# A change to a kernel

A Trainium2 kernel in raw Bass. Each change is traced through the code before it is run; then its result is given, and at the end why.

## The inputs

From the reference program:

~~~python
kernel_name = 'mk_xattn_seq_d2_seqx_r4_f3f353'
~~~

The reference program's inputs, by name, type and shape:

~~~text
x: float32 [8, 100, 512]
ctx_2048: float32 [8, 361, 512]
L0_xattn_w_q: float32 [512, 512]
L0_xattn_w_k: float32 [512, 512]
L0_xattn_w_v: float32 [512, 512]
L0_xattn_w_o: float32 [512, 512]
L0_xattn_alpha: float32 []
L1_xattn_ln1_scale: float32 [512]
L1_xattn_ln1_offset: float32 [512]
L1_xattn_wq1: float32 [512, 2048]
L1_xattn_bq1: float32 [2048]
L1_xattn_wk1: float32 [512, 2048]
L1_xattn_bk1: float32 [2048]
L1_xattn_wv1: float32 [512, 2048]
L1_xattn_bv1: float32 [2048]
L1_xattn_wo1: float32 [2048, 512]
L1_xattn_bo1: float32 [512]
L1_xattn_bias_k1: float32 [1, 1, 16, 128]
L1_xattn_bias_v1: float32 [1, 1, 16, 128]
L1_xattn_ln2_scale: float32 [512]
L1_xattn_ln2_offset: float32 [512]
L1_xattn_wq2: float32 [512, 2048]
L1_xattn_bq2: float32 [2048]
L1_xattn_wk2: float32 [512, 2048]
L1_xattn_bk2: float32 [2048]
L1_xattn_wv2: float32 [512, 2048]
L1_xattn_bv2: float32 [2048]
L1_xattn_wo2: float32 [2048, 512]
L1_xattn_bo2: float32 [512]
L1_xattn_bias_k2: float32 [1, 1, 16, 128]
L1_xattn_bias_v2: float32 [1, 1, 16, 128]
L1_xattn_ln_mlp_scale: float32 [512]
L1_xattn_ln_mlp_offset: float32 [512]
L1_xattn_w_fc1: float32 [512, 2048]
L1_xattn_b_fc1: float32 [2048]
L1_xattn_w_fc2: float32 [2048, 512]
L1_xattn_b_fc2: float32 [512]
~~~

## The kernel

This version passes the check below. Parts that the changes do not touch are left out, as marked.

~~~python
from contextlib import ExitStack
import numpy as np
import concourse.bass as bass
from concourse import mybir
F32 = mybir.dt.float32
F32R = mybir.dt.float32r
ACT = mybir.ActivationFunctionType
ALU = mybir.AluOpType
AX_X = mybir.AxisListType.X
P = 128
B, L, D = 8, 100, 512
S = 361
T = S + 1
H = 16
DC = D // P
HALVES = 2
NB = B // HALVES
N = NB * L
# ... lines 19 to 21 left out
LAYERS = 2
PAIRS = H // 2
STEPS = 2 * NB
# ... lines 25 to 28 left out
BQ, BK, BV, BIAS_K = range(4)
Y_BANKS = (0, 1, 0, 1, 0, 1, 2, 0)
WQ, WK, WV, WO = range(4)
SCALE_COL, OFFSET_COL, RES_COL = range(3)
def build(nc, xT_d, ctxT_d, ctx_d, l0w_d, alpha_d, pair_w_d, cols_d, rows_d, norm_d, mlp_w_d, mlp_b_d, out_d):
    with ExitStack() as ctx:
# ... lines 35 to 48 left out
        cols = sb("cols", [P, 4, LAYERS * H])
        bq_c, bk_c, bv_c = (sb(n, [P, 2]) for n in ("bq_c", "bk_c", "bv_c"))
        mlp_b = sb("mlp_b", [P, FB])
        mlp_b_c = sb("mlp_b_c", [P, 2])
        xT = sb("xT", [P, DC, N])
# ... lines 54 to 81 left out
        pT_hi, pT_lo = split("pT", [P, 3, 2, L])
# ... lines 83 to 85 left out
        vb_rows = sb("vb_rows", [1, 2, 2 * P])
        dv = sb("dv", [1, 2 * P])
        dv_hi, dv_lo = split("dvs", [1, 2 * P])
        psum = ctx.enter_context(nc.psum_tensor("psum", [P, 8, 512], F32))
        bank = [psum[:, j, :] for j in range(8)]
        K_BANK, S_BANK, PT_BANK, U_BANK, R_BANK = 0, 1, 2, 3, 5
        def sems(names):
            return [sem(n) for n in names.split()]
        const_ready, const0, x_ready = sems("const_ready const0 x_ready")
        x_ld, alpha_ld, cols_ld, ct_ld, cr_clear = sems("x_ld alpha_ld cols_ld ct_ld cr_clear")
        cr_ld = sem("cr_ld")
        l0w_ld = [sem(f"l0w_ld{j}") for j in range(4)]
# ... lines 98 to 104 stand in the diff
        wq_hi_s, wk_hi_s, wv_hi_s, wo_hi_s = sems("wq_hi_s wk_hi_s wv_hi_s wo_hi_s")
        wq_done, wk_done, wv_done, wo_done = sems("wq_done wk_done wv_done wo_done")
        vb_ld, dv_s, dv_hi_s, dv_lo_s = sems("vb_ld dv_s dv_hi_s dv_lo_s")
        bq_ready, bk_ready, bv_ready, kcol_hi, kcol_lo = sems("bq_ready bk_ready bv_ready kcol_hi kcol_lo")
        q_mm, q_hi_s, q_lo_s, k_mm, k_hi_s, k_lo_s = sems("q_mm q_hi_s q_lo_s k_mm k_hi_s k_lo_s")
        s_mm, s_max, s_neg, s_exp, s_rcp, s_norm = sems("s_mm s_max s_neg s_exp s_rcp s_norm")
        pt_mm, pt_hi_s, pt_lo_s, pb_s, u_mm, u_hi_s, u_lo_s = sems("pt_mm pt_hi_s pt_lo_s pb_s u_mm u_hi_s u_lo_s")
        o_mm, o_hi_s, o_lo_s, y_mm, y_add = sems("o_mm o_hi_s o_lo_s y_mm y_add")
        mstage_ld = [sem(f"mstage_ld{j}") for j in range(2)]
        mw_hi_s, w1_ready, w2_ready, mlp_b_ready = sems("mw_hi_s w1_ready w2_ready mlp_b_ready")
        g_mm, g_gelu, g_hi_s, g_lo_s, m_mm, m_add = sems("g_mm g_gelu g_hi_s g_lo_s m_mm m_add")
        landed = sem("landed")
        def wait(eng, s, base, local, first):
            if first and local <= 0:
                return
            eng.wait_ge(s, base + local)
        def chunk(ap, c):
# ... lines 122 to 127 stand in the diff
            body(0, True, False)
            with eng.Fori(1, PAIRS - 1) as pair:
                body(pair, False, False)
            body(PAIRS - 1, False, True)
        def x_is(half, blocks):
            return half * 4 + (blocks + 1)
        def steps_before(sb_, i, first):
            return (sb_, i, first) if i >= 0 else (sb_ - STEPS, i + STEPS, False)
        block = ctx.enter_context(nc.Block())
        @block.sync
        def _(sp):
            sp.dma_start(alpha_col[:, :], alpha_d.partition_broadcast(P)).then_inc(alpha_ld, 16)
            sp.dma_start(cols[:, :, :], cols_d).then_inc(cols_ld, 16)
            sp.dma_start(mlp_b[:, :], mlp_b_d).then_inc(landed, 16)
            with sp.Fori(0, HALVES) as half:
                sp.wait_ge(x_ready, x_is(half, 0))
                for b in range(NB):
                    if b >= 1:
                        sp.wait_ge(ct_lo_s, half * NB + b)
                    sp.dma_start(ct_stage[:, :, :], ctxT_d[bass.ds(half * NB + b, 1)].rearrange("o p c s -> (o p) c s"))\
                      .then_inc(ct_ld, 16)
                    if b >= 1:
                        sp.wait_ge(cr_lo_s, half * NB + b)
                    else:
                        sp.wait_ge(cr_clear, half + 1)
                    rows = ctx_d[bass.ds(half * NB + b, 1)].rearrange("o s d -> (o s) d")
                    sp.dma_start(cr_stage[1:CH, 0, :], rows[0:CH - 1, :]).then_inc(cr_ld, 16)
                    sp.dma_start(cr_stage[0:CH, 1, :], rows[CH - 1:2 * CH - 1, :]).then_inc(cr_ld, 16)
                    sp.dma_start(cr_stage[0:CH - 1, 2, :], rows[2 * CH - 1:S, :]).then_inc(cr_ld, 16)
                    if b == 0:
                        sp.wait_ge(landed, half * (16 * DC) + 16)
                        sp.dma_start(xT[:, :, :], xT_d[bass.ds(half, 1)].rearrange("o p c n -> (o p) c n")).then_inc(x_ld, 16)
                with sp.Fori(0, LAYERS) as l:
                    ph = half * LAYERS + l
                    sp.wait_ge(x_ready, half * 4 + l + 2)
                    sp.dma_start(norm_p[:, :, :], norm_d[bass.ds(l, 1)].rearrange("o p c k -> (o p) c k"))\
                      .then_inc(norm_ld, 16)
                    pg = ph * PAIRS
                    def load(slot, w, pair):
                        sp.dma_start(stage[slot][:, :, :],
                                     pair_w_d[bass.ds((l * PAIRS + pair) * 4 + w, 1)].rearrange("o p u n -> (o p) u n"))\
                          .then_inc(stage_ld[slot], 16)
                    def load_wo(pair):
                        sp.wait_ge(wv_done, (pg + pair) * 2 + 2)
                        load(0, WO, pair)
                        if not isinstance(pair, int) or pair > 0:
                            sp.wait_ge(dv_s, pg + pair)
                        sp.dma_start(vb_rows[:, :, :], rows_d[bass.ds(l * PAIRS + pair, 1)]).then_inc(vb_ld, 16)
                    load(1, WQ, 0)
                    sp.wait_ge(wq_done, pg * 2 + 2)
                    load(1, WK, 0)
                    def load_pair(pair, first, last):
                        if not first:
                            load_wo(pair - 1)
# ... lines 182 to 192 stand in the diff
                sp.dma_start(norm_p[:, :, :], norm_d[LAYERS]).then_inc(norm_ld, 16)
                def load_mlp(pair, first, last):
                    for u in range(2):
                        wait(sp, w2_ready, half * FB + pair * 2, u - 1, first)
                        sp.dma_start(stage[u][:, :, :],
                                     mlp_w_d[bass.ds(pair * 2 + u, 1)].rearrange("o p m n -> (o p) m n"))\
                          .then_inc(mstage_ld[u], 16)
                pairs(sp, load_mlp)
                for m in range(DC):
                    sp.wait_ge(m_add, half * FB * DC + (DC * (FB - 1) + m + 1))
                    sp.dma_start(out_d[bass.ds(half, 1), :, m, :].rearrange("o p n -> (o p) n"), xT[:, m, :])\
                      .then_inc(landed, 16)
            sp.wait_ge(landed, (HALVES * DC + 1) * 16)
        @block.gpsimd
        def _(pool):
            def copy(out, in_):
                return nc.gpsimd.tensor_tensor(out, in_, zero_col[0:in_.shape[0], :].broadcast_to(tuple(in_.shape)), ALU.add)
# ... lines 210 to 217 left out
            with pool.Fori(0, HALVES) as half:
# ... lines 219 to 224 left out
                with pool.Fori(0, LAYERS) as l:
                    ph = half * LAYERS + l
                    pool.wait_ge(x_ready, half * 4 + l + 2)
                    pg = ph * PAIRS
# ... lines 229 to 233 left out
                    def split_wq(pair, first):
                        pool.wait_ge(stage_ld[1], (pg + pair) * 32 + 16)
                        for u in range(2):
                            wait(pool, q_mm, (pg + pair) * 2, u - 1, first)
                            split_one(wq_hi[:, u, :], wq_lo[:, u, :], 1, u, wq_hi_s, wq_done, pair)
                    def split_wk(pair, first):
                        pool.wait_ge(stage_ld[1], (pg + pair) * 32 + 32)
                        for u in range(2):
                            wait(pool, k_mm, (pg + pair) * STEPS, u - 1, first)
                            split_one(wk_hi[:, u, :], wk_lo[:, u, :], 1, u, wk_hi_s, wk_done, pair)
                    def split_wv(pair, first):
                        pool.wait_ge(stage_ld[0], (pg + pair) * 32 + 16)
                        for u in range(2):
                            wait(pool, o_mm, (pg + pair) * 2, u - 1, first)
                            split_one(wv_hi[:, u, :], wv_lo[:, u, :], 0, u, wv_hi_s, wv_done, pair)
                    def split_wo(pair, u, first):
                        if u == 0:
                            pool.wait_ge(stage_ld[0], (pg + pair) * 32 + 32)
                        wait(pool, y_mm, (pg + pair) * 8, 4 * u, first)
                        split_one(wo_hi[:, :], wo_lo[:, :], 0, u, wo_hi_s, wo_done, pair)
                    def bias_rows(pair):
                        pool.wait_ge(vb_ld, (pg + pair) * 16 + 16)
                        nc.gpsimd.tensor_tensor(dv[:, :], vb_rows[:, 1, :], vb_rows[:, 0, :], ALU.subtract)\
                          .then_inc(dv_s, 1)
                        pool.wait_ge(dv_s, pg + pair + 1)
                        copy(dv_hi[:, :], dv[:, :]).then_inc(dv_hi_s, 1)
# ... lines 260 to 286 stand in the diff
                    for u in range(2):
                        pool.wait_ge(mstage_ld[u], half * (PAIRS * 16) + (pair * 16 + 16))
                        wait(pool, g_mm, fb, u - 1, first)
                        copy(wk_hi[:, u, :], stage[u][:, 0, :]).then_inc(mw_hi_s, 1)
                        pool.wait_ge(mw_hi_s, fb * 2 + (2 * u + 1))
                        nc.gpsimd.tensor_tensor(wk_lo[:, u, :], stage[u][:, 0, :], wk_hi[:, u, :].bitcast(F32),
                                                ALU.subtract).then_inc(w1_ready, 1)
                        if first and u == 0:
                            pool.wait_ge(n_lo, half * 6 + 6)
                        wait(pool, m_mm, fb * DC, (u - 1) * DC, first)
                        copy(w2_hi[:, u, :], stage[u][:, 1, :]).then_inc(mw_hi_s, 1)
                        pool.wait_ge(mw_hi_s, fb * 2 + (2 * u + 2))
# ... lines 299 to 302 left out
        def _(pe):
# ... lines 304 to 311 left out
            def single_head(half):
# ... lines 313 to 334 left out
                for b in range(NB):
# ... lines 336 to 338 left out
                    mm.then_inc(lp_mm, 1)
                    if b + 1 < NB:
                        scores0(b + 1)
                    pe.wait_ge(lp_lo, half * NB + (b + 1))
                    pe.wait_ge(cr_lo_s, half * NB + (b + 1))
                    if b >= 1:
                        pe.wait_ge(lu_lo, half * NB + b)
# ... lines 346 to 350 left out
                    mm.then_inc(lu_mm, 1)
                pe.wait_ge(lu_lo, half * NB + NB)
                for m in range(DC):
                    product(bank[m][:, 0:N], lambda c: chunk(vo_hi[:, c, :], m), lambda c: chunk(vo_lo[:, c, :], m),
                            lambda c: h_hi[:, c, :], lambda c: h_lo[:, c, :]).then_inc(ld_mm, 1)
            def norm_sums(k2):
                for n in range(2):
                    for c in range(DC):
                        mm = pe.matmul(bank[n][:, 0:NQ], mean_w[:, :], xT[:, c, piece(n)], start=(c == 0),
# ... lines 360 to 367 left out
            def layer(half, l):
                ph = half * LAYERS + l
# ... lines 370 to 372 left out
                def queries(pair2, u, r):
                    pe.wait_ge(wq_done, pair2 + (u + 1))
                    product(bank[R_BANK + r][:, 0:N], lambda c: chunk(wq_hi[:, u, :], c), lambda c: chunk(wq_lo[:, u, :], c),
                            lambda c: h_hi[:, c, :], lambda c: h_lo[:, c, :]).then_inc(q_mm, 1)
                def prob_rows(st, i, first):
                    pe.wait_ge(s_norm, st + (i + 1))
                    wait(pe, pt_lo_s, st, i, first)
                    for t, (t0, rows) in enumerate(CHUNKS):
                        mm = pe.transpose(bank[PT_BANK][0:rows, t * L:(t + 1) * L], prob[0:L, t0:t0 + rows],
                                          ident[0:L, 0:L])
                    mm.then_inc(pt_mm, 1)
                def attend(st, b, first):
                    pe.wait_ge(pt_lo_s, st + (2 * b + 2))
                    for m in range(DC):
                        if m % 2 == 0:
                            wait(pe, u_lo_s, st, 2 * b - 1 + m // 2, first)
                        out = bank[U_BANK + m // 2][:, (m % 2) * 2 * L:(m % 2 + 1) * 2 * L]
                        for t, (_, rows) in enumerate(CHUNKS):
                            mm = mm3(out, chunk(r_hi[0:rows, 3 * b + t, :], m), chunk(r_lo[0:rows, 3 * b + t, :], m),
                                     pT_hi[0:rows, t, :, :], pT_lo[0:rows, t, :, :], start=(t == 0), stop=(t == 2))
                        if m % 2 == 1:
                            mm.then_inc(u_mm, 1)
                def outputs(pg):
                    pe.wait_ge(u_lo_s, pg * STEPS)
                    pe.wait_ge(dv_lo_s, pg)
                    pe.wait_ge(pb_s, pg * NB)
                    for u in range(2):
                        pe.wait_ge(wv_done, pg * 2 - 1 + u)
                        out = bank[R_BANK + 1 + u][:, 0:N]
                        for c in range(DC):
                            mm3(out, chunk(wv_hi[:, u, :], c), chunk(wv_lo[:, u, :], c), u_hi[:, c, u, :], u_lo[:, c, u, :],
# ... lines 404 to 423 stand in the diff
                        if b == 0:
                            pe.wait_ge(wk_done, pg * 2 + (u + 1))
# ... lines 426 to 456 stand in the diff
                    if b == 0:
                        pe.wait_ge(kcol_lo, pg * 2 + (u + 1))
                        pe.wait_ge(q_lo_s, pg * 2 + (u + 1))
# ... lines 460 to 474 stand in the diff
                pe.wait_ge(n_lo, half * 6 + 6)
                def hidden(fb, u, first):
                    pe.wait_ge(w1_ready, fb + (u + 1))
                    wait(pe, g_gelu, fb, u - 1, first)
                    product(bank[u % 2][:, 0:N], lambda c: chunk(wk_hi[:, u % 2, :], c),
                            lambda c: chunk(wk_lo[:, u % 2, :], c), lambda c: h_hi[:, c, :], lambda c: h_lo[:, c, :])\
                        .then_inc(g_mm, 1)
                def mlp_steps(pair, first, last):
                    fb = half * FB + pair * 2
                    for u in range(2):
                        if not (last and u == 1):
# ... lines 486 to 488 left out
                        for m in range(DC):
                            wait(pe, m_add, fb * DC, (u - 1) * DC + m + 1, first)
# ... lines 491 to 494 left out
            with pe.Fori(0, HALVES) as half:
                pe.wait_ge(x_ready, x_is(half, 0))
                single_head(half)
                with pe.Fori(0, LAYERS) as l:
# ... lines 499 to 501 left out
        def _(act):
            def copy(out, in_):
                return nc.scalar.activation(out, in_, ACT.Copy)
            def single_head(half):
                for j in range(4):
                    act.dma_start(l0w[j][:, :, :], l0w_d[j]).then_inc(l0w_ld[j], 16)
                for b in range(NB):
# ... lines 509 to 512 left out
                    if b == 0:
                        act.wait_ge(x_ld, half * 16 + 16)
                        copy(h_hi[:, :, :], xT[:, :, :]).then_inc(x_hi_s, 1)
# ... lines 516 to 527 left out
                for b in range(NB):
                    act.wait_ge(lp_mm, half * NB + (b + 1))
                    copy(p0_hi[0:CH, :, :].rearrange("p t q -> p (t q)"), bank[6][0:CH, 0:3 * L]).then_inc(lp_hi, 1)
                    if b + 1 < NB:
                        exp0(b + 1)
                    act.wait_ge(lu_mm, half * NB + (b + 1))
                    copy(h_hi[:, :, batch(b)], bank[7][:, 0:DC * L].rearrange("p (m q) -> p m q", q=L)).then_inc(lu_hi, 1)
# ... lines 535 to 545 left out
            def layer(half, l):
                ph = half * LAYERS + l
                norm_act(half * 6 + l * 2)
                act.wait_ge(n_lo, half * 6 + l * 2 + 2)
                def exps(st, i, first):
                    act.wait_ge(s_neg, st + (i + 1))
                    wait(act, pt_mm, st, i, first)
# ... lines 553 to 555 left out
                def prob_hi(pg, i, first):
                    b, u = divmod(i, 2)
                    act.wait_ge(pt_mm, pg * STEPS + (i + 1))
                    if u == 0:
                        wait(act, pb_s, pg * NB, b, first)
                    copy(pT_hi[0:CH, :, u, :], bank[PT_BANK][0:CH, 0:3 * L].rearrange("p (t q) -> p t q", q=L))\
                        .then_inc(pt_hi_s, 1)
                def attended_hi(st, b):
                    for a in range(2):
                        act.wait_ge(u_mm, st + (2 * b + a + 1))
                        copy(u_hi[:, 2 * a:2 * a + 2, :, batch(b)],
                             bank[U_BANK + a][:, 0:4 * L].rearrange("p (m u q) -> p m u q", u=2, q=L)).then_inc(u_hi_s, 1)
                def outputs_hi(pg, u):
                    act.wait_ge(o_mm, pg * 2 - 1 + u)
                    if u == 0:
                        act.wait_ge(bv_ready, pg)
                    else:
                        act.wait_ge(y_mm, pg * 8 - 4)
                    nc.scalar.activation(o_hi[:, :], bank[R_BANK + 1 + u][:, 0:N], ACT.Identity,
                                         bias=bv_c[:, u:u + 1]).then_inc(o_hi_s, 1)
                def q_hi_of(pg, u, r):
                    act.wait_ge(q_mm, pg * 2 + (u + 1))
                    if u == 0:
                        act.wait_ge(bq_ready, pg + 1)
                    nc.scalar.activation(q_hi[:, u, :], bank[R_BANK + r][:, 0:N], ACT.Identity,
                                         bias=bq_c[:, u:u + 1]).then_inc(q_hi_s, 1)
                def pair_steps(pair, first, last):
                    pg = ph * PAIRS + pair
                    st = pg * STEPS
                    for i in range(STEPS):
                        u = i % 2
                        act.wait_ge(k_mm, st + (i + 1))
                        if i == 0:
                            act.wait_ge(bk_ready, pg + 1)
# ... lines 590 to 620 stand in the diff
                norm_act(half * 6 + 4)
                act.wait_ge(n_lo, half * 6 + 6)
                def mlp_act(pair, first, last):
                    fb = half * FB + pair * 2
                    for u in range(2):
                        act.wait_ge(g_mm, fb + (u + 1))
                        act.wait_ge(mlp_b_ready, fb + (u + 1))
                        wait(act, g_lo_s, fb, u - 1, first)
                        nc.scalar.activation(gelu[:, u, :], bank[u][:, 0:N], ACT.Gelu, bias=mlp_b_c[:, u:u + 1])\
                          .then_inc(g_gelu, 1)
                        act.wait_ge(g_gelu, fb + (u + 1))
                        wait(act, m_mm, fb * DC, DC * (u - 1), first)
# ... lines 633 to 635 left out
            with act.Fori(0, HALVES) as half:
                act.wait_ge(x_ready, x_is(half, 0))
                single_head(half)
                with act.Fori(0, LAYERS) as l:
# ... lines 640 to 642 left out
        def _(dve):
# ... lines 644 to 646 left out
            def low_biased(out, value, bias, hi):
                return nc.vector.scalar_tensor_tensor(out=out, in0=value, scalar=bias, in1=hi.bitcast(F32), op0=ALU.add,
# ... lines 649 to 651 left out
            def maxima(st, scores, scale, mm, max_s, neg_s, count):
# ... lines 653 to 655 left out
                nc.vector.tensor_scalar(st[:, 1:2], st[:, 0:1], -scale, None, ALU.mult).then_inc(neg_s, 1)
            def normalise(st, p, exp_s, rcp_s, norm_s, count):
# ... lines 658 to 660 left out
                nc.vector.tensor_scalar(p, p, st[:, 3:4], None, ALU.mult).then_inc(norm_s, 1)
            def single_head(half):
                nc.vector.memset(cr_stage[:, :, :], 0.0).then_inc(cr_clear, 1)
                nc.vector.memset(prob0[:, 0:1], 0.0)
                for b in range(NB):
# ... lines 666 to 668 left out
                    if b == 0:
                        dve.wait_ge(x_hi_s, half + 1)
                        low(h_lo[:, :, :], xT[:, :, :], h_hi[:, :, :]).then_inc(x_lo_s, 1)
# ... lines 672 to 681 left out
                    maxima(st, bank[4 + b % 2][0:L, 1:T], FULL_SCALE, ls_mm, ls_max, ls_neg, count)
                    normalise(st, prob0[0:L, 1:T], ls_exp, ls_rcp, ls_norm, count)
                softmax0(0)
                for b in range(NB):
                    dve.wait_ge(lp_hi, half * NB + (b + 1))
                    low(p0_lo[0:CH, :, :].rearrange("p t q -> p (t q)"), bank[6][0:CH, 0:3 * L],
                        p0_hi[0:CH, :, :].rearrange("p t q -> p (t q)")).then_inc(lp_lo, 1)
                    if b + 1 < NB:
                        softmax0(b + 1)
                    dve.wait_ge(lu_hi, half * NB + (b + 1))
                    low(h_lo[:, :, batch(b)], bank[7][:, 0:DC * L].rearrange("p (m q) -> p m q", q=L),
                        h_hi[:, :, batch(b)]).then_inc(lu_lo, 1)
# ... lines 694 to 701 stand in the diff
                    dve.wait_ge(n_mean, k2 + n + 1)
                    mean = bank[n][:, 0:NQ].unsqueeze(1).broadcast_to((P, DC, NQ))
                    nc.vector.tensor_tensor(cen[:, n, :, :], xT[:, :, piece(n)], mean, sub).then_inc(n_cen, 1)
                dve.wait_ge(norm_ld, norms * 16 + 16)
                dve.wait_ge(n_cen, k2 + 2)
                for c in range(DC):
                    r = nc.vector.tensor_scalar(xT[:, c, :], xT[:, c, :], norm_p[:, c, RES_COL:RES_COL + 1], None,
                                                ALU.add)
                r.then_inc(n_res, 1)
                for n in range(2):
                    dve.wait_ge(n_sd, k2 + n + 1)
                    nc.vector.reciprocal(rstd[:, n, :], rstd[:, n, :]).then_inc(n_rstd, 1)
                    dve.wait_ge(n_rstd, k2 + n + 1)
                    r = rstd[:, n, :].unsqueeze(1).broadcast_to((P, DC, NQ))
                    nc.vector.tensor_tensor(cen[:, n, :, :], cen[:, n, :, :], r, ALU.mult).then_inc(n_scaled, 1)
                    dve.wait_ge(n_scaled, k2 + n + 1)
                    for c in range(DC):
                        f = nc.vector.tensor_scalar(cen[:, n, c, :], cen[:, n, c, :],
                                                    norm_p[:, c, SCALE_COL:SCALE_COL + 1],
                                                    norm_p[:, c, OFFSET_COL:OFFSET_COL + 1], ALU.mult, ALU.add)
# ... lines 722 to 725 left out
            def layer(half, l):
                ph = half * LAYERS + l
                norm_dve(half * 6 + l * 2, half * 3 + l)
                def column(out, kind, pair, ready, n=2, u=0):
                    src = cols[:, kind, bass.ds(l * H + (pair * 2 + u), n)]
                    return nc.vector.tensor_scalar(out, src, 0.0, None, ALU.add).then_inc(ready, 1)
                def queries_lo(pg, u, r):
                    dve.wait_ge(q_hi_s, pg * 2 + (u + 1))
                    low_biased(q_lo[:, u, :], bank[R_BANK + r][:, 0:N], bq_c[:, u:u + 1], q_hi[:, u, :]).then_inc(q_lo_s, 1)
                def softmax(st, i):
                    maxima(stats[0:L, i % 2, :], bank[S_BANK][0:L, 0:T], HEAD_SCALE, s_mm, s_max, s_neg, st + (i + 1))
                    normalise(stats[0:L, i % 2, :], prob[0:L, :], s_exp, s_rcp, s_norm, st + (i + 1))
                def prob_lo(pg, i):
                    b, u = divmod(i, 2)
                    dve.wait_ge(pt_hi_s, pg * STEPS + (i + 1))
                    low(pT_lo[0:CH, :, u, :], bank[PT_BANK][0:CH, 0:3 * L].rearrange("p (t q) -> p t q", q=L),
                        pT_hi[0:CH, :, u, :]).then_inc(pt_lo_s, 1)
                    if u == 1:
                        dve.wait_ge(pt_lo_s, pg * STEPS + (i + 1))
                        nc.vector.tensor_copy(pb_hi[0:1, :, batch(b)], pT_hi[0:1, 0, :, :].bitcast(F32))
                        nc.vector.tensor_copy(pb_lo[0:1, :, batch(b)], pT_lo[0:1, 0, :, :].bitcast(F32)).then_inc(pb_s, 1)
                def attended_lo(st, b):
                    for a in range(2):
                        dve.wait_ge(u_hi_s, st + (2 * b + a + 1))
                        low(u_lo[:, 2 * a:2 * a + 2, :, batch(b)],
                            bank[U_BANK + a][:, 0:4 * L].rearrange("p (m u q) -> p m u q", u=2, q=L),
                            u_hi[:, 2 * a:2 * a + 2, :, batch(b)]).then_inc(u_lo_s, 1)
                def outputs_lo(pg, u):
                    dve.wait_ge(o_hi_s, pg * 2 - 1 + u)
                    low_biased(o_lo[:, :], bank[R_BANK + 1 + u][:, 0:N], bv_c[:, u:u + 1], o_hi[:, :]).then_inc(o_lo_s, 1)
                def add_pieces(pg, u):
                    for m in range(DC):
                        y = u * DC + m
                        dve.wait_ge(y_mm, pg * 8 + (y - 7))
                        nc.vector.tensor_tensor(xT[:, m, :], bank[R_BANK + Y_BANKS[y]][:, 0:N], xT[:, m, :], ALU.add)\
                          .then_inc(y_add, 1)
                def pair_steps(pair, first, last):
                    pg = ph * PAIRS + pair
                    st = pg * STEPS
                    for i in range(STEPS):
                        u = i % 2
                        dve.wait_ge(k_hi_s, st + (i + 1))
                        low_biased(k_lo[:, u, 1:T], bank[K_BANK][:, 1:T], bk_c[:, u:u + 1], k_hi[:, u, 1:T])\
                            .then_inc(k_lo_s, 1)
                        if i < 2:
                            column(k_hi[:, u, 0:1], BIAS_K, pair, kcol_hi, 1, u)
                            dve.wait_ge(kcol_hi, pg * 2 + (u + 1))
                            low(k_lo[:, u, 0:1], cols[:, BIAS_K, bass.ds(l * H + (pair * 2 + u), 1)], k_hi[:, u, 0:1])\
                                .then_inc(kcol_lo, 1)
# ... lines 775 to 825 stand in the diff
                def bias(f, u):
                    nc.vector.tensor_scalar(mlp_b_c[:, u:u + 1], mlp_b[:, bass.ds(f, 1)], 0.0, None, ALU.add)\
                      .then_inc(mlp_b_ready, 1)
                def gate_lo(fb, u):
                    dve.wait_ge(g_hi_s, fb + (u + 1))
                    low(g_lo[:, u % 2, :], gelu[:, u % 2, :], g_hi[:, u % 2, :]).then_inc(g_lo_s, 1)
                def mlp_dve(pair, first, last):
                    fb = half * FB + pair * 2
                    for u in range(2):
                        if not last:
                            bias(pair * 2 + (u + 2), u)
                        if not (last and u == 1):
                            gate_lo(fb, u + 1)
                        for m in range(DC):
                            dve.wait_ge(m_mm, fb * DC + (u * DC + m + 1))
                            nc.vector.tensor_tensor(xT[:, m, :], bank[2 + m][:, 0:N], xT[:, m, :], ALU.add)\
# ... lines 842 to 854 left out
            with dve.Fori(0, HALVES) as half:
                single_head(half)
                with dve.Fori(0, LAYERS) as l:
                    layer(half, l)
                mlp_block(half)
def kernel(**inputs):
# ... lines 861 to 866 left out
    def head_cols(m):
        return rows(np.moveaxis(m.reshape(D, H, P), 1, 0)).reshape(H, P, D)
    def both(name):
        return np.stack([a[f"L1_xattn_{name}1"], a[f"L1_xattn_{name}2"]])
    def layer_w(i):
        w = {n: a[f"L1_xattn_{n}{i}"] for n in ("wq", "wk", "wv", "wo")}
        m = np.stack([head_cols(w["wq"]), head_cols(w["wk"]), head_cols(w["wv"]), w["wo"].reshape(H, P, D)])
        return m.reshape(4, PAIRS, 2, P, D).transpose(1, 0, 3, 2, 4)
    def norm_cols(*names):
        return np.stack([a[f"L1_xattn_{n}"].reshape(DC, P).T for n in names], 2)
    arrays = {
        "xT": rows(a["x"].reshape(HALVES, N, D).transpose(0, 2, 1)),
# ... lines 879 to 883 left out
        "pair_w": np.concatenate([layer_w(1), layer_w(2)]).reshape(LAYERS * PAIRS * 4, P, 2, D),
        "cols": np.stack([both(n).reshape(LAYERS * H, P).T for n in ("bq", "bk", "bv", "bias_k")], 1),
        "v_rows": np.stack([both("bv").reshape(LAYERS * PAIRS, 2 * P), both("bias_v").reshape(LAYERS * PAIRS, 2 * P)], 1),
# ... lines 887 to 900 left out
~~~

## The check

Each version is built for the chip and then run in the instruction-level simulator with its race detector on. The run must end, and the outputs must be finite and agree with the reference within bounds. A version can fail by a data race, a semaphore race, a deadlock, NaN or inf, wrong values, a read of memory that it has not written, or a refusal by the build. The simulator fills memory that was never written with NaN and refuses most reads of bytes that still belong to an earlier tile.

## Change 1, to the kernel above

~~~diff
--- before.py
+++ after.py
@@ -98,7 +98,7 @@
         x_hi_s, x_lo_s, ct_hi_s, ct_lo_s, cr_hi_s, cr_lo_s = sems("x_hi_s x_lo_s ct_hi_s ct_lo_s cr_hi_s cr_lo_s")
         lw_mm, lw_hi, lw_lo, lq_mm, lq_hi, lq_lo = sems("lw_mm lw_hi lw_lo lq_mm lq_hi lq_lo")
         ls_mm, ls_max, ls_neg, ls_exp, ls_rcp, ls_norm = sems("ls_mm ls_max ls_neg ls_exp ls_rcp ls_norm")
-        lp_mm, lp_hi, lp_lo, lu_mm, lu_hi, lu_lo, ld_mm, ld_add = sems("lp_mm lp_hi lp_lo lu_mm lu_hi lu_lo ld_mm ld_add")
+        lp_mm, lp_hi, lp_lo, lu_mm, lu_hi, lu_lo, ld_mm = sems("lp_mm lp_hi lp_lo lu_mm lu_hi lu_lo ld_mm")
         norm_ld, n_mean, n_cen, n_sq, n_var, n_sd, n_rstd, n_scaled, n_full, n_hi, n_lo, n_res = sems(
             "norm_ld n_mean n_cen n_sq n_var n_sd n_rstd n_scaled n_full n_hi n_lo n_res")
         stage_ld = [sem(f"stage_ld{j}") for j in range(2)]
@@ -122,6 +122,8 @@
             return ap[:, c * P:(c + 1) * P]
         def piece(n):
             return slice(n * NQ, (n + 1) * NQ)
+        def added(half, l):
+            return half * (DC + LAYERS * PAIRS * 8) + l * (PAIRS * 8) + DC
         def batch(b):
             return slice(b * L, (b + 1) * L)
         def pairs(eng, body):
@@ -182,11 +184,11 @@
                         if not last:
                             sp.wait_ge(wk_done, (pg + pair) * 2 + 2)
                             load(1, WQ, pair + 1)
-                        wait(sp, wo_done, (pg + pair) * 2, 0, first)
-                        load(0, WV, pair)
                         if not last:
                             sp.wait_ge(wq_done, (pg + pair) * 2 + 4)
                             load(1, WK, pair + 1)
+                        wait(sp, wo_done, (pg + pair) * 2, 0, first)
+                        load(0, WV, pair)
                     pairs(sp, load_pair)
                     load_wo(PAIRS - 1)
                 sp.wait_ge(x_ready, x_is(half, 3))
@@ -260,27 +262,27 @@
                         pool.wait_ge(dv_hi_s, pg + pair + 1)
                         nc.gpsimd.tensor_tensor(dv_lo[:, :], dv[:, :], dv_hi[:, :].bitcast(F32), ALU.subtract)\
                           .then_inc(dv_lo_s, 1)
-                    def values_side(pair, first):
-                        split_wo(pair, 0, first)
-                        bias_rows(pair)
-                        split_wo(pair, 1, False)
+                    def split_pair(pair, first, last):
+                        if not first:
+                            split_wo(pair - 1, 0, isinstance(pair, int) and pair == 1)
+                            bias_rows(pair - 1)
+                        if not last:
+                            split_wq(pair + 1, False)
+                        if not first:
+                            split_wo(pair - 1, 1, False)
+                        if not last:
+                            split_wk(pair + 1, False)
+                        split_wv(pair, first)
                     split_wq(0, True)
                     split_wk(0, True)
-                    split_wq(1, False)
-                    split_wv(0, True)
-                    split_wk(1, False)
-                    values_side(0, True)
-                    split_wq(2, False)
-                    split_wv(1, False)
-                    split_wk(2, False)
+                    split_pair(0, True, False)
+                    split_pair(1, False, False)
                     with pool.Fori(2, PAIRS - 1) as pair:
-                        values_side(pair - 1, False)
-                        split_wq(pair + 1, False)
-                        split_wv(pair, False)
-                        split_wk(pair + 1, False)
-                    values_side(PAIRS - 2, False)
-                    split_wv(PAIRS - 1, False)
-                    values_side(PAIRS - 1, False)
+                        split_pair(pair, False, False)
+                    split_pair(PAIRS - 1, False, True)
+                    split_wo(PAIRS - 1, 0, False)
+                    bias_rows(PAIRS - 1)
+                    split_wo(PAIRS - 1, 1, False)
                 pool.wait_ge(x_ready, x_is(half, 3))
                 def split_mlp(pair, first, last):
                     fb = half * FB + pair * 2
@@ -404,20 +406,20 @@
                                 start=(c == 0), stop=False)
                         mm3(out, dv_hi[0:1, u * P:(u + 1) * P], dv_lo[0:1, u * P:(u + 1) * P], pb_hi[0:1, u, :],
                             pb_lo[0:1, u, :], start=False, stop=True).then_inc(o_mm, 1)
-                def project(pg, u):
+                def project(pg, ya, u):
                     pe.wait_ge(o_lo_s, pg * 2 - 1 + u)
                     pe.wait_ge(wo_done, pg * 2 - 1 + u)
                     for m in range(DC):
                         y = u * DC + m
                         before = {2: 0, 3: 1, 4: 2, 5: 3, 7: 4}.get(y)
                         if before is not None:
-                            pe.wait_ge(y_add, pg * 8 + (before - 7))
+                            pe.wait_ge(y_add, ya + (before + 1))
                         mm3(bank[R_BANK + Y_BANKS[y]][:, 0:N], chunk(wo_hi, m), chunk(wo_lo, m), o_hi[:, :], o_lo[:, :])\
                             .then_inc(y_mm, 1)
                 def pair_steps(pair, first, last):
                     pg = ph * PAIRS + pair
                     st = pg * STEPS
-                    before = None if first else pg - 1
+                    ya = added(half, l) + (pair - 1) * 8
                     for i in range(STEPS):
                         b, u = divmod(i, 2)
                         ctx_b = slice(b * T, (b + 1) * T)
@@ -426,31 +428,29 @@
                         wait(pe, k_lo_s, st, i, first)
                         product(bank[K_BANK][:, 0:T], lambda c: chunk(wk_hi[:, u, :], c), lambda c: chunk(wk_lo[:, u, :], c),
                                 lambda c: c_hi[:, c, ctx_b], lambda c: c_lo[:, c, ctx_b]).then_inc(k_mm, 1)
+                        if i == 0:
+                            if not first:
+                                attend((pg - 1) * STEPS, 2, False)
+                                pe.wait_ge(y_add, ya)
+                            queries(pg * 2, 0, 1)
+                        if i == 1:
+                            queries(pg * 2, 1, 0)
+                        if i == 2 and not first:
+                            attend((pg - 1) * STEPS, 3, False)
+                        if i == 3 and not first:
+                            outputs(pg)
+                        if i == 4 or i == 6:
+                            attend(st, i // 2 - 2, first)
+                        if i == 5 and not first:
+                            project(pg, ya, 0)
+                        if i == 7 and not first:
+                            project(pg, ya, 1)
+                        if not first or i >= 2:
+                            prob_rows(*steps_before(st, i - 2, first))
                         if i >= 1:
                             scores_at(pg, i - 1, first)
                         elif not first:
-                            scores_at(before, STEPS - 1, False)
-                        if i % 2 == 1:
-                            if i >= 3:
-                                attend(st, (i - 3) // 2, first)
-                            elif not first:
-                                attend(before * STEPS, NB - 1, False)
-                        if i == 0:
-                            queries(pg * 2, 1, 0)
-                        if i == 2 and not first:
-                            outputs(pg)
-                        if i == 4 and not first:
-                            project(pg, 0)
-                        if i == 6 and not first:
-                            project(pg, 1)
-                        if i == 7 and not last:
-                            if not first:
-                                pe.wait_ge(y_add, pg * 8)
-                            queries(pg * 2 + 2, 0, 1)
-                        if i >= 1:
-                            prob_rows(st, i - 1, first)
-                        elif not first:
-                            prob_rows(before * STEPS, STEPS - 1, False)
+                            scores_at(pg - 1, STEPS - 1, False)
                 def scores_at(pg, i, first):
                     b, u = divmod(i, 2)
                     pe.wait_ge(k_lo_s, pg * STEPS + (i + 1))
@@ -460,15 +460,18 @@
                     wait(pe, s_exp, pg * STEPS, i, first)
                     mm3(bank[S_BANK][0:L, 0:T], q_hi[:, u, batch(b)], q_lo[:, u, batch(b)],
                         k_hi[:, u, :], k_lo[:, u, :]).then_inc(s_mm, 1)
-                queries(ph * H, 0, 1)
                 pairs(pe, pair_steps)
                 end = ph * PAIRS + (PAIRS - 1)
+                ya = added(half, l) + (PAIRS - 1) * 8
+                attend(end * STEPS, 2, False)
+                prob_rows(end * STEPS, STEPS - 2, False)
                 scores_at(end, STEPS - 1, False)
                 prob_rows(end * STEPS, STEPS - 1, False)
-                attend(end * STEPS, NB - 1, False)
+                attend(end * STEPS, 3, False)
+                pe.wait_ge(y_add, ya)
                 outputs(end + 1)
-                project(end + 1, 0)
-                project(end + 1, 1)
+                project(end + 1, ya, 0)
+                project(end + 1, ya, 1)
             def mlp_block(half):
                 pe.wait_ge(x_ready, x_is(half, 3))
                 norm_sums(half * 6 + 4)
@@ -590,31 +593,33 @@
                         wait(act, s_mm, st, i - 1, first)
                         nc.scalar.activation(k_hi[:, u, 1:T], bank[K_BANK][:, 1:T], ACT.Identity,
                                              bias=bk_c[:, u:u + 1]).then_inc(k_hi_s, 1)
+                        if i == 0:
+                            if not first:
+                                attended_hi((pg - 1) * STEPS, 2)
+                            q_hi_of(pg, 0, 1)
+                        if i == 1:
+                            q_hi_of(pg, 1, 0)
+                        if i == 2 and not first:
+                            attended_hi((pg - 1) * STEPS, 3)
+                        if i == 3 and not first:
+                            outputs_hi(pg, 0)
+                        if i == 4 or i == 6:
+                            attended_hi(st, i // 2 - 2)
+                        if i == 5 and not first:
+                            outputs_hi(pg, 1)
+                        if i >= 2:
+                            prob_hi(pg, i - 2, first)
+                        elif not first:
+                            prob_hi(pg - 1, STEPS + i - 2, False)
                         if not first or i >= 1:
                             exps(*steps_before(st, i - 1, first))
-                        if i % 2 == 1:
-                            if i >= 3:
-                                attended_hi(st, (i - 3) // 2)
-                            elif not first:
-                                attended_hi((pg - 1) * STEPS, NB - 1)
-                        if i == 0:
-                            q_hi_of(pg, 1, 0)
-                        if i == 2 and not first:
-                            outputs_hi(pg, 0)
-                        if i == 4 and not first:
-                            outputs_hi(pg, 1)
-                        if i == 7 and not last:
-                            q_hi_of(pg + 1, 0, 1)
-                        if i >= 1:
-                            prob_hi(pg, i - 1, first)
-                        elif not first:
-                            prob_hi(pg - 1, STEPS - 1, False)
-                q_hi_of(ph * PAIRS, 0, 1)
                 pairs(act, pair_steps)
                 end = ph * PAIRS + (PAIRS - 1)
+                attended_hi(end * STEPS, 2)
+                prob_hi(end, STEPS - 2, False)
                 exps(end * STEPS, STEPS - 1, False)
                 prob_hi(end, STEPS - 1, False)
-                attended_hi(end * STEPS, NB - 1)
+                attended_hi(end * STEPS, 3)
                 outputs_hi(end + 1, 0)
                 outputs_hi(end + 1, 1)
             def mlp_block(half):
@@ -694,8 +699,8 @@
                 for m in range(DC):
                     dve.wait_ge(ld_mm, half * DC + (m + 1))
                     nc.vector.scalar_tensor_tensor(out=xT[:, m, :], in0=bank[m][:, 0:N], scalar=alpha_col[:, 0:1],
-                                                   in1=xT[:, m, :], op0=ALU.mult, op1=ALU.add).then_inc(ld_add, 1)
-                dve.wait_ge(ld_add, half * DC + DC)
+                                                   in1=xT[:, m, :], op0=ALU.mult, op1=ALU.add).then_inc(y_add, 1)
+                dve.wait_ge(y_add, added(half, 0))
                 block_done()
             def norm_dve(k2, norms):
                 for n in range(2):
@@ -775,51 +780,55 @@
                         if i == 7 and not last:
                             dve.wait_ge(k_lo_s, st + STEPS)
                             column(bk_c[:, :], BK, pair + 1, bk_ready)
-                        softmax(*((st, i - 1) if i >= 1 else ((pg - 1) * STEPS, STEPS - 1))) if i >= 1 or not first else None
-                        if i % 2 == 1:
-                            if i >= 3:
-                                attended_lo(st, (i - 3) // 2)
-                            elif not first:
-                                attended_lo((pg - 1) * STEPS, NB - 1)
                         if i == 0:
+                            if not first:
+                                attended_lo((pg - 1) * STEPS, 2)
+                            dve.wait_ge(bq_ready, pg + 1)
+                            queries_lo(pg, 0, 1)
+                        if i == 1:
                             queries_lo(pg, 1, 0)
-                        if i == 1:
+                        if i == 2:
                             if not last:
                                 dve.wait_ge(q_lo_s, pg * 2 + 2)
                                 column(bq_c[:, :], BQ, pair + 1, bq_ready)
                             if not first:
                                 column(bv_c[:, :], BV, pair - 1, bv_ready)
-                        if i == 2 and not first:
+                                attended_lo((pg - 1) * STEPS, 3)
+                        if i == 3 and not first:
                             dve.wait_ge(bv_ready, pg)
                             outputs_lo(pg, 0)
-                        if i == 4 and not first:
+                        if i == 4 or i == 6:
+                            attended_lo(st, i // 2 - 2)
+                        if i == 5 and not first:
                             add_pieces(pg, 0)
                             outputs_lo(pg, 1)
-                        if i == 6 and not first:
+                        if i == 7 and not first:
                             add_pieces(pg, 1)
-                        if i == 7 and not last:
-                            dve.wait_ge(bq_ready, pg + 2)
-                            queries_lo(pg + 1, 0, 1)
+                        if i >= 2:
+                            prob_lo(pg, i - 2)
+                        elif not first:
+                            prob_lo(pg - 1, STEPS + i - 2)
                         if i >= 1:
-                            prob_lo(pg, i - 1)
+                            softmax(st, i - 1)
                         elif not first:
-                            prob_lo(pg - 1, STEPS - 1)
+                            softmax((pg - 1) * STEPS, STEPS - 1)
                 column(bq_c[:, :], BQ, 0, bq_ready)
                 column(bk_c[:, :], BK, 0, bk_ready)
                 dve.wait_ge(bk_ready, ph * PAIRS + 1)
-                queries_lo(ph * PAIRS, 0, 1)
                 pairs(dve, pair_steps)
                 end = ph * PAIRS + (PAIRS - 1)
+                attended_lo(end * STEPS, 2)
+                prob_lo(end, STEPS - 2)
                 softmax(end * STEPS, STEPS - 1)
+                column(bv_c[:, :], BV, PAIRS - 1, bv_ready)
                 prob_lo(end, STEPS - 1)
-                column(bv_c[:, :], BV, PAIRS - 1, bv_ready)
-                attended_lo(end * STEPS, NB - 1)
+                attended_lo(end * STEPS, 3)
                 dve.wait_ge(bv_ready, end + 1)
                 outputs_lo(end + 1, 0)
                 add_pieces(end + 1, 0)
                 outputs_lo(end + 1, 1)
                 add_pieces(end + 1, 1)
-                dve.wait_ge(y_add, end * 8 + 8)
+                dve.wait_ge(y_add, added(half, l) + PAIRS * 8)
                 block_done()
             def mlp_block(half):
                 norm_dve(half * 6 + 4, half * 3 + 2)
~~~

### Trace

1. The diff, hunk by hunk.
 - `ld_add` is dropped.
 - `added(half, l)` is new: half*132 + l*64 + 4.
 - SP: WK(pair+1) is loaded before WV(pair), on stage slots 1 and 0.
 - Pool: the split order becomes wo0, bias rows, wq, wo1, wk, wv.
 - PE: `project` and `ya` use the new count on `y_add`. `queries` moves to i=0/1 (banks 6, 5), `attend` to i=4/6/0/2 (banks 3, 4), `outputs` to i=3 (banks 6, 7), `project` to i=5/7 (banks 5 to 7), `prob_rows` to lag 2 (bank 2). The tail follows suit.
 - ACT: the same moves for `q_hi_of`, `attended_hi`, `outputs_hi`, `prob_hi`.
 - DVE: the single-head adds now increment `y_add`. The same moves apply, and the bq column goes to i=2.

2. Count of `y_add`. Each half gives 4 single-head adds and 2 layers of 8 pairs by 8 adds, so 132. The MLP add is visibly waited as `m_add`. For half 0, layer 0, `added` = 4; layer 1, 68; half 1, 136. Projections inside pair p belong to p-1, and p-1 pairs precede them, so `ya = added + (pair-1)*8` is exact. `before=0` waits ya+1, the first add. The tail has ya = added+56 and DVE ends on added+64. Only DVE increments it, and the values agree.

3. Loads against splits. For pair p, SP issues WO(p-1) after wv_done(p-1), WQ(p+1) after wk_done(p), WK(p+1) after wq_done(p+1), and WV(p) after both wo_done(p-1). Pool runs wo(p-1,0), rows, wq(p+1), wo(p-1,1), wk(p+1), wv(p). Does Pool ever need a load that SP has behind a later Pool step? WK(p+1) needs only wq(p+1), and WV(p) needs only wo(p-1,1); both are earlier on Pool. Slot 1 still alternates WQ, WK (`*32+16`, `*32+32`) and slot 0 WV, WO. At p=0, WV(0) skips its wait, as the layer's x_ready wait stands before it. At p=7 only WO(6), then WV(7) and WO(7) remain. No cycle.

4. Pool against PE. wo(p-1,1) waits `y_mm` for the first projection at PE i=5, whose own need is wo(p-1,0). wk(p+1) waits K products i=6 and 7 of pair p, and PE needs it only in pair p+1. i=7's projection needs wo(p-1,1), which stands before wk on Pool, so that does not cross. wv(p) waits outputs(p-1) at PE i=3, and is used at i=3 of p+1. Overwriting `dv_hi` in `bias_rows(p-1)` is safe: the preceding wo(p-1,0) waits y_mm >= (pg-1)*8, thus after outputs of p-2.

5. The step order is: PE K(i), extras, rows(i-2), scores(i-1); ACT k_hi(i), extras, prob_hi(i-2), exp(i-1); DVE k_lo(i), extras, prob_lo(i-2), softmax(i-1). rows(i-2) needs softmax(i-2), from the previous step. exp(i-1) waits pt_mm for rows(i-2), which PE issues before scores(i-1). Had those two been swapped nothing would lock either, but `prob` is overwritten only after its transpose in any case. k_hi(i) waits scores(i-2), issued in step i-1. No wait points forward.

6. Could `pT` be overwritten under `attend`? At i=4 attend(0) needs pt_lo count 2 (rows 0 and 1, at i=2 and 3), and stands before rows(2). At i=6 attend(1) stands before rows(4); at the next i=0, attend(2) before rows(6); at i=2, attend(3) before rows(0). prob_hi waits pt_mm of the later transposes, and the Trainium skill's TensorE page states that matmuls complete in program order. The tail keeps attend(2), rows(6), scores(7), rows(7), attend(3).

7. `pb_hi` batch 0 of the new pair is written in prob_lo(1) at DVE i=3, while `outputs(pg)` reads the old pair's values at PE i=3. prob_lo(1) waits pt_hi, which waits pt_mm count 2; rows(1) follows both output groups on PE. Closed by that chain. `u_hi` batch 0 is rewritten only after attend(0) at i=4, again behind outputs.

8. The queries. q_hi[:,0] is rewritten after q_mm of the query at i=0, which follows scores(6) at the previous i=7. q_hi[:,1] is rewritten after the query at i=1, which follows scores(7) at i=0. scores(0) at i=1 waits q_lo count +1, and DVE gives it at i=0. The bq column for the next pair waits `q_lo_s` pg*2+2, by which time ACT has read both columns. The DVE wait for bq_ready pg+1 is met by the initial column, or by i=2 of the previous pair.

9. R banks. Query 0 in bank 6 follows `y_add >= ya`, so y5 is drained; query 1 in bank 5 follows y7. Outputs u=0 in bank 6 come after scores(0) waited q_lo. Outputs u=1 in bank 7 follow the y6 add. y0 in bank 5 at i=5 follows o_lo, which DVE issues after reading query 1, and scores(1) already waited q_lo +2. y1 in bank 6 follows o_lo(0), y6 in bank 7 follows o_lo(1). In the tail, the added wait on ya covers banks 6 and 7. The skill's PSUM page makes same-bank overlap between engines an error; each handoff here has a semaphore.

10. Projections against adds. At PE i=5, y2 waits add 0, and DVE reaches add_pieces at i=5 once k_lo(5) is done, whose K product precedes the projection. ACT's outputs_hi(1) waits y_mm pg*8-4, all four pieces; DVE adds them first, then waits o_hi. At i=7, y7 waits add 4, the first add in DVE's i=7. bv_c is rewritten at i=2 after the previous pair's o_hi and o_lo; bv_ready equals pg in pairs, and end+1 in the tail.

11. U banks: attend(0) waits u_lo st-1 and st, met by attended_lo(3) at DVE i=2. `outputs` waits u_lo pg*8, also met there. The removed `ld_add` has no printed use left; lines left out cannot be judged. `added` is defined before every block.

12. Forecast: the riskiest new access is the `pb` rewrite beside `outputs`, closed by the pt_mm chain of rows(1). No fault was found in counts, order or banks, so a pass is expected.

Verdict before the run: it passes the check (chance of passing: 92 in 100).

### Result

The version passed the check.

## Why change 1 passed

A near version failed with a data race:

~~~text
RaceCondition: Single-core race (core 0)
WRITE(pT_hi) without proper synchronization with prior op READ(pT_hi) which is PE instruction #3159, but this WRITE is only synchronized with PE instructions through #3144.
Prior Instruction I-2739 :  PE Matmult out=[dt.float32@psum_set+1736:[[4096, 128], [1, 200]]] in=[dt.float32r@pT_hi_set:[[600, 121], [1, 200]], dt.float32r@ctx_rows_lo_set+3200:[[6144, 121], [1, 128]]] start_tensor_calc=False stop_tensor_calc=False tile_size=(128, 128) tile_position=(0, 0) 
[cut]
~~~

From that version to this one:

~~~diff
--- before.py
+++ after.py
@@ -464,7 +464,7 @@
                 end = ph * PAIRS + (PAIRS - 1)
                 ya = added(half, l) + (PAIRS - 1) * 8
+                attend(end * STEPS, 2, False)
                 prob_rows(end * STEPS, STEPS - 2, False)
                 scores_at(end, STEPS - 1, False)
-                attend(end * STEPS, 2, False)
                 prob_rows(end * STEPS, STEPS - 1, False)
                 attend(end * STEPS, 3, False)
@@ -616,7 +616,7 @@
                 pairs(act, pair_steps)
                 end = ph * PAIRS + (PAIRS - 1)
+                attended_hi(end * STEPS, 2)
                 prob_hi(end, STEPS - 2, False)
                 exps(end * STEPS, STEPS - 1, False)
-                attended_hi(end * STEPS, 2)
                 prob_hi(end, STEPS - 1, False)
                 attended_hi(end * STEPS, 3)
@@ -818,8 +818,8 @@
                 pairs(dve, pair_steps)
                 end = ph * PAIRS + (PAIRS - 1)
+                attended_lo(end * STEPS, 2)
                 prob_lo(end, STEPS - 2)
                 softmax(end * STEPS, STEPS - 1)
                 column(bv_c[:, :], BV, PAIRS - 1, bv_ready)
-                attended_lo(end * STEPS, 2)
                 prob_lo(end, STEPS - 1)
                 attended_lo(end * STEPS, 3)
~~~

The tightest place is the layer's tail. `pT` holds one batch, and `prob_hi(end, STEPS - 2, False)` writes batch 3's u=0 half over batch 2's. Its printed wait on PE's count is `act.wait_ge(pt_mm, pg * STEPS + (i + 1))`, the seventh transpose set.

In the passing order `attend(end * STEPS, 2, False)` stands before `prob_rows(end * STEPS, STEPS - 2, False)`. So that count also means batch 2's reads are over: the Trainium skill's TensorE page says matmuls start and complete in program order. ACT's `attended_hi(end * STEPS, 2)` before `prob_hi` adds a second closure through `u_mm`.

The near version put both after. `pt_mm` then covered only PE work before `attend`. The message says this: the write is synchronized through #3144, the read is #3159. Offset 1736 is 1536+200, bank 3 with m=1; `ctx_rows_lo` offset 3200 is 6*512+128, so 3*b+t=6: batch 2, t=0. The writer's line is cut; it is likely `prob_hi` for step 6. The deciding rule, that a write must be ordered after the earlier read, comes from the message; the orders come from the code. On a chip `attend` could read batch 3's values (not run).

The trace in hindsight. The forecast was right. Step 6 decided it: "The tail keeps attend(2), rows(6), scores(7), rows(7), attend(3)", with `pt_mm` and in-order matmul completion. It did not name the second closure, `attended_hi` waiting `u_mm` before `prob_hi`. Recounted: 4+2*64=132, 136 for the second half, `ya` in the tail at added+56. Step 12 named the `pb` rewrite as riskiest; the near version broke `pT` in the tail instead, though the same `pt_mm` chain guards both. The pass settles, for the simulator, the `y_add` counts and the absence of a cycle. Step 11 left unseen lines open.

To carry over. When a software pipeline's lag changes, recheck its tail: each compute instruction that reads a single-buffered tile must be, or stand on its engine before, the compute instruction whose semaphore releases the next write, or the writer needs another wait or an explicit drain that covers that read.
